# A change to a kernel

A Trainium2 kernel in raw Bass. Each change is traced through the code before it is run; then its result is given, and at the end why.

## The inputs

The reference program's inputs, by name, type and shape:

~~~text
L0_attn_x: float32 [2, 2048, 256]
L0_attn_qkv_w: float32 [768, 256]
L0_attn_qkv_b: float32 [768]
L0_attn_out_w: float32 [256, 256]
L0_attn_out_b: float32 [256]
L0_ffn_router_w0: float32 [256, 32]
L0_ffn_wg0: float32 [32, 256, 128]
L0_ffn_wu0: float32 [32, 256, 128]
L0_ffn_wd0: float32 [32, 128, 256]
L0_ffn_router_w1: float32 [256, 32]
L0_ffn_wg1: float32 [32, 256, 128]
L0_ffn_wu1: float32 [32, 256, 128]
L0_ffn_wd1: float32 [32, 128, 256]
L1_attn_Wq: float32 [256, 256]
L1_attn_Wk: float32 [256, 256]
L1_attn_Wv: float32 [256, 256]
L1_attn_Wb: float32 [256, 16]
L1_attn_Wg: float32 [256, 16]
L1_attn_Wo: float32 [256, 256]
L1_attn_bo: float32 [256]
L1_attn_ln1_g: float32 [256]
L1_attn_ln1_b: float32 [256]
L1_attn_ln2_g: float32 [256]
L1_attn_ln2_b: float32 [256]
L1_attn_w1: float32 [256, 1024]
L1_attn_b1: float32 [1024]
L1_attn_w2: float32 [1024, 256]
L1_attn_b2: float32 [256]
L1_ffn_norm_g: float32 [256]
L1_ffn_norm_b: float32 [256]
L1_ffn_slot_g: float32 [256]
L1_ffn_slot_b: float32 [256]
L1_ffn_scale: float32 [1]
L1_ffn_slot_embeds: float32 [16, 64, 256]
L1_ffn_Wg: float32 [16, 256, 512]
L1_ffn_bg: float32 [16, 512]
L1_ffn_Wu: float32 [16, 256, 512]
L1_ffn_bu: float32 [16, 512]
L1_ffn_Wd: float32 [16, 512, 256]
L1_ffn_bd: float32 [16, 256]
~~~

## The kernel

This version passes the check below. Parts that the changes do not touch are left out, as marked.

~~~python
from contextlib import ExitStack
import numpy as np
import concourse.bass as bass
from concourse import mybir
F32 = mybir.dt.float32
BF16 = mybir.dt.bfloat16
I32 = mybir.dt.int32
U32 = mybir.dt.uint32
ALU = mybir.AluOpType
ACT = mybir.ActivationFunctionType
X = mybir.AxisListType.X
P = 128
# ... lines 13 to 15 left out
S = 2048
T = B * S
NT = T // P
ST = S // P
# ... lines 20 to 29 left out
    def before(self, t, back=None):
        back = self.ahead if back is None else back
        return t * self.per + (self.ahead - back + 1) * self.per
class Transfers:
    def __init__(self, sems, per=1, soft=False):
        self.sems, self.per, self.primed, self.ring = sems, per, 0 if soft else 32, len(sems)
# ... lines 36 to 38 left out
    def at(self, t, p):
        step = 32 // self.ring
# ... lines 41 to 45 left out
    def before(self, t, p):
        step = 32 // self.ring
# ... lines 48 to 65 left out
class Semaphores:
# ... lines 67 to 72 left out
    def take(self, name, soft=False):
        if soft:
            return self.lasting.enter_context(self.nc.semaphore(name))
# ... lines 76 to 85 left out
class Phase:
    def __init__(self, nc, name, sems):
        self.nc, self.name, self.sems, self.ctx = nc, name, sems, ExitStack()
# ... lines 89 to 93 left out
    def sb(self, name, shape, dt=F32):
        return self.ctx.enter_context(self.nc.sbuf_tensor(f"{self.name}_{name}", shape, dt))
    def ps(self, name, shape, dt=F32):
        return self.ctx.enter_context(self.nc.psum_tensor(f"{self.name}_{name}", shape, dt))
# ... lines 98 to 118 left out
GP = GT * P
# ... lines 120 to 135 left out
def rope_tables():
# ... lines 137 to 141 left out
    both = np.stack([lay(cos), lay(sin)], axis=1)
# ... lines 143 to 289 left out
def phase_attention(nc, sems, qk_sb, v_sb, o_sb, ident, ident_bf, zeros, slots_x, slots_y, zeroed):
# ... lines 291 to 309 left out
    with Phase(nc, "att", sems) as ph:
# ... lines 311 to 385 left out
        def _(pool):
# ... lines 387 to 409 left out
            def split_keys(n, h, p):
# ... lines 411 to 424 left out
                pool.tensor_copy(ks[:, :, 1:6:4, :], ks[:, :, 0:1, :].to_broadcast([P, ST, 2, HD])).then_inc(split_k.sem, 1)
# ... lines 426 to 454 left out
            def step(n, h, p, j, left, first):
# ... lines 456 to 477 left out
        def _(pe):
# ... lines 479 to 505 left out
            def first_pass(n, p, i):
                tile, c = divmod(i, CH)
# ... lines 508 to 514 left out
            def score(n, p, j, q):
                chunk, group = divmod(j, GS)
# ... lines 517 to 523 left out
            def against_v(n, p, j):
                chunk, group = divmod(j, GS)
# ... lines 526 to 535 left out
            def step(n, h, p, j, left, first):
                c, g = divmod(j, GS)
# ... lines 538 to 546 left out
                if g == 1 and not (first and c == 0):
# ... lines 548 to 565 left out
                elif not first:
# ... lines 567 to 580 left out
            heads(step)(pe)
        @block.scalar
        def _(act):
# ... lines 584 to 600 left out
            def step(n, h, p, j, left, first):
                c, g = divmod(j, GS)
# ... lines 603 to 608 left out
                if g == 0 and not (first and c == 0):
# ... lines 610 to 625 left out
            heads(step)(act)
        @block.vector
        def _(v):
# ... lines 629 to 636 left out
            def reduce(n, p, i):
                tile, c = divmod(i, CH)
                v.wait_ge(max_scores.sem, max_scores.at(n, i + 1))
                v.tensor_reduce(maxes[:, p, tile, c:c + 1], ps_m[bank(p, i)][:, :], X, ALU.max).then_inc(reduced.sem, 1)
                if i % UI == UI - 1:
                    find_max(n, p, i // UI)
            def find_max(n, p, c):
                v.wait_ge(reduced.sem, reduced.at(n, (c + 1) * UI))
                v.wait_ge(max_split.sem, max_split.at(n, 4 * (c - 1)))
                v.tensor_reduce(neg_max[:, c % 2, :], maxes[:, p, c * WT:(c + 1) * WT, :], X, ALU.max,
                                negate=True).then_inc(max_found.sem, 1)
            def output(n, chunk):
                v.wait_ge(o_turned.sem, o_turned.at(n, chunk + 1))
                v.wait_ge(o_out.sem, o_out.at(n, 2 * chunk - 2))
                v.tensor_reduce(o_sum[:, chunk % 2, :, :],
                                ps_tro[:, :].rearrange("q (t g e) -> q t e g", t=WT, g=GK)[:, :, 0:HD + 1, :],
                                X, ALU.add).then_inc(o_summed.sem, 1)
            def step(n, h, p, j, left, first):
                c, g = divmod(j, GS)
# ... lines 656 to 658 left out
                if g == 1 and not (first and c == 0):
# ... lines 660 to 662 left out
            heads(step)(v)
            v.wait_ge(o_out.sem, o_out.at(2 * H - 1))
            v.reciprocal(sums[:, :, :], sums[:, :, :]).then_inc(divided, 1)
            v.wait_ge(divided, 1)
            out = o_sb[:, :, :].rearrange("q n (h d) -> q (n h) d", h=H)
            v.tensor_tensor(out, out, sums[:, :, :].rearrange("q n h -> q (n h)").unsqueeze(2).to_broadcast([P, NT * H, HD]),
                            ALU.mult).then_inc(divided, 1)
E = 32
G = 2
GE = G * E
TOPK = 2
HID = 128
SLOT_TILES = T * TOPK // P + E
SLOTS = SLOT_TILES * P
def phase_route(nc, sems, x, o_sb, out_w, out_b, routers, x1_sb, xn_sb, lg_sb, top_val, top_idx, ident):
    N = NT // GT
    with Phase(nc, "route", sems) as ph:
        w_in = ph.sb("w_in", [P, KD, D])
        w_t = ph.sb("w_t", [P, KD, D])
        r_w = ph.sb("r_w", [P, KD, GE])
# ... lines 683 to 698 left out
        ps_l = [ph.ps(f"ps_l{i}", [P, GT, 2 * GE]) for i in range(2)]
# ... lines 700 to 720 left out
        def _(sp):
# ... lines 722 to 724 left out
            for g, r in enumerate(routers):
                sp.dma_start(r_w[:, :, g * E:(g + 1) * E], r.rearrange("(k p) e -> p k e", p=P)).then_inc(consts_in, 16)
# ... lines 727 to 732 left out
        def _(pool):
# ... lines 734 to 738 left out
            def add_bias(t, p):
                pool.wait_ge(x_landed.sems[p], x_landed.at(t, p))
                pool.tensor_tensor(x_in[:, p, :, :], x_in[:, p, :, :], bias[:, :, :].to_broadcast([P, GT, D]), ALU.add).then_inc(x_b_ready.sem, 1)
# ... lines 742 to 746 left out
        def _(pe):
# ... lines 748 to 768 left out
            def route(t, p):
# ... lines 770 to 777 left out
                for i in range(GT):
                    for k in range(KD):
                        mm = pe.matmul(ps_l[p][:, i, 0:GE], turn_t[:, 1, k, i * P:(i + 1) * P], r_w[:, k, :], start=(k == 0), stop=(k == KD - 1))
# ... lines 781 to 783 left out
        def _(act):
# ... lines 785 to 799 left out
            def keep_x(t, p):
# ... lines 801 to 806 left out
                nc.scalar.copy(flat(xn_sb[:, bass.ds(t * GT, GT), :]), flat(xn[:, p, :, :])).then_inc(kept_xn.sem, 1)
            staged(act, N, fetch, keep_o, keep_x)
        @block.vector
        def _(v):
# ... lines 811 to 819 left out
            def top(t, p):
                v.wait_ge(routed.sem, routed.at(t))
                hold(v, gate)
                v.tensor_copy(lg_sb[:, bass.ds(t * GT, GT), :], ps_l[p][:, :, 0:GE]).then_inc(topped.sem, 1)
                v.wait_ge(topped.sem, topped.before(t, 1))
                hold(v, gate)
                for i in range(GT):
                    for g in range(G):
                        v.max(val8[:, i, g, :], ps_l[p][:, i, g * E:(g + 1) * E]).then_inc(topped.sem, 1)
                v.wait_ge(topped.sem, topped.at(t, 1 + G * GT))
                hold(v, gate)
                for i in range(GT):
                    for g in range(G):
                        v.max_index(idx8[:, i, g, :], val8[:, i, g, :], ps_l[p][:, i, g * E:(g + 1) * E]).then_inc(topped.sem, 1)
                v.wait_ge(topped.sem, topped.at(t, 1 + 2 * G * GT))
                hold(v, gate)
                v.tensor_copy(top_val[:, bass.ds(t * GT, GT), :, :].rearrange("q n g k -> q (n g) k"),
                              val8[:, :, :, 0:TOPK].rearrange("q n g k -> q (n g) k")).then_inc(topped.sem, 1)
# ... lines 838 to 844 stand in the diff
        iota_t = ph.sb("iota_t", [1, TE])
        idx_f = ph.sb("idx_f", [P, NT, G, TOPK])
# ... lines 847 to 858 stand in the diff
        tiles_i = ph.sb("tiles_i", [P, GE], I32)
        tiles_f = ph.sb("tiles_f", [P, GE])
        ones_f = ph.sb("ones_f", [P, E])
        ends = ph.sb("ends", [P, GE])
        starts = ph.sb("starts", [P, G, E])
        pos_f = ph.sb("pos_f", [P, NT, G, TOPK])
        past = ph.sb("past", [1, TE, E])
        count_f = ph.sb("count_f", [1, G, TE])
        ps_w = [ph.ps(f"ps_w{i}", [P, 512]) for i in range(NT * GE // 512)]
        ps_n = ph.ps("ps_n", [P, 512])
        made = ph.sem("made")
        step = ph.sem("step")
        exped = ph.sem("exped")
        counted = ph.sem("counted")
        n = {}
        block = ph.block()
        @block.vector
        def _(v):
            done = [0]
            def did(ins, name=None):
                ins.then_inc(step, 1)
                done[0] += 1
                if name:
                    n[name] = done[0]
            def settle():
# ... lines 884 to 892 stand in the diff
                                ALU.subtract))
            did(v.tensor_tensor(gap[:, :, :, :].rearrange("q t g k -> q (t g) k"),
                                top_val[:, :, :, :].rearrange("q t g k -> q (t g) k"),
                                top_val[:, :, :, 0:1].rearrange("q t g k -> q (t g) k").to_broadcast([P, NT * G, TOPK]),
                                ALU.subtract), "shifted")
            v.wait_ge(made, 6)
            for r in range(TOPK):
                did(v.tensor_tensor(hot[r][:, :, :, :].rearrange("q t g e -> q (t g) e"),
                                    top_idx[:, :, :, r:r + 1].rearrange("q t g k -> q (t g) k").to_broadcast([P, NT * G, E]),
                                    iota_e[:, :].unsqueeze(1).to_broadcast([P, NT * G, E]), ALU.is_equal))
# ... lines 903 to 928 stand in the diff
            did(v.tensor_copy(tiles_i[:, :], tiles_f[:, :]))
            settle()
            did(v.tensor_scalar(tiles_i[:, :], tiles_i[:, :], P.bit_length() - 1, None, ALU.logical_shift_right))
            settle()
            did(v.tensor_copy(tiles_f[:, :], tiles_i[:, :]))
            settle()
            for g in range(G):
                did(v.tensor_tensor_scan(ends[:, g * E:(g + 1) * E], ones_f[:, :], tiles_f[:, g * E:(g + 1) * E],
                                         0.0, ALU.mult, ALU.add))
            settle()
            did(v.tensor_tensor(starts[:, :, :].rearrange("q g e -> q (g e)"), ends[:, :], tiles_f[:, :], ALU.subtract))
# ... lines 940 to 945 stand in the diff
                                    iota_t[:, :].unsqueeze(2).to_broadcast([1, TE, E]), ALU.is_le))
                settle()
# ... lines 948 to 971 stand in the diff
            act.wait_ge(step, n["shifted"])
            nc.scalar.activation(work[:, :, :, :], work[:, :, :, :], ACT.Exp).then_inc(exped, 1)
            nc.scalar.activation(gap[:, :, :, :], gap[:, :, :, :], ACT.Exp).then_inc(exped, 1)
        @block.tensor
        def _(pe):
            pe.wait_ge(made, 6)
            pe.wait_ge(step, n["before"])
            pe.matmul(ps_n[:, 0:GE], ones[:, :], before[:, NT, :], start=True, stop=True).then_inc(counted, 1)
            NB = 512 // GE
            for i, ps in enumerate(ps_w):
                pe.matmul(ps[:, :], tri[:, :], both[:, i * NB:(i + 1) * NB, :].rearrange("q t e -> q (t e)"),
                          start=True, stop=False)
                mm = pe.matmul(ps[:, :], ones[:, :], before[:, i * NB:(i + 1) * NB, :].rearrange("q t e -> q (t e)"),
                               start=False, stop=True)
            mm.then_inc(counted, 1)
        @block.gpsimd
        def _(pool):
            pool.iota(iota_e[:, :], pattern=[[1, E]], base=0, channel_multiplier=0,
                      allow_small_or_imprecise_dtypes=True).then_inc(made, 1)
            pool.iota(iota_t[:, :], pattern=[[1, TE]], base=0, channel_multiplier=0,
                      allow_small_or_imprecise_dtypes=True).then_inc(made, 1)
            pool.memset(ones[:, :], 1.0).then_inc(made, 1)
            pool.memset(tri[:, :], 1.0).then_inc(made, 1)
            pool.wait_ge(made, 4)
# ... lines 996 to 1007 stand in the diff
    for n in range(rows // (2 * P)):
        sp.dma_start(view[n], zeros[:, 0:2 * D]).then_inc(zeroed, 16)
    for g in range(G):
        end = (g + 1) * (SLOTS + P)
        sp.dma_start(slots_y[end - P:end, :], zeros[:, 0:D]).then_inc(zeroed, 16)
ZEROINGS = G * (SLOTS + P) // (2 * P) + G
def load_gate_up(sp, w_gu, wg, wu, landed):
    for k in range(KD):
        for i, w in enumerate((wg, wu)):
            sp.dma_start(w_gu[:, k, :, i, :], w[:, k * P:(k + 1) * P, :].rearrange("e p h -> p e h")).then_inc(landed, 16)
CHUNK = 4
def phase_experts(nc, sems, g, w_gu, w_d, next_w_d, weights, next_down, w_landed, down_landed, xn_sb, pos, scattered,
                  slots_x, slots_y, tile_expert, ident):
    N = SLOT_TILES
    base = g * (SLOTS + P)
    with Phase(nc, f"experts{g}", sems) as ph:
# ... lines 1024 to 1034 left out
        chunk_landed = [ph.sem(f"chunk_landed{c}") for c in range(E // CHUNK if g else 0)]
# ... lines 1036 to 1048 left out
        def _(sp):
# ... lines 1050 to 1054 left out
            def load_chunk(c):
                own = slice(c * CHUNK, (c + 1) * CHUNK)
                for k in range(KD):
                    for i, w in enumerate((wg, wu)):
                        sp.dma_start(w_gu[:, k, own, i, :],
                                     w[own, k * P:(k + 1) * P, :].rearrange("e p h -> p e h")).then_inc(chunk_landed[c], 16)
            sp.wait_ge(scattered[g], 16 * SCATTERS)
            def load(t, p):
                sp.wait_ge(turned.sem, turned.at(t * GT - GT - 1))
                hold(sp, gate)
                sp.dma_start(xs[:, p * GT:(p + 1) * GT, :],
                             slots_x[bass.ds(t * GP + base, GP), :].rearrange("(n q) c -> q n c", q=P)).then_inc(x_landed.sems[p], 32)
                if g and isinstance(t, int) and t < 2:
                    for c in range(1) if t == 0 else range(1, E // CHUNK):
# ... lines 1069 to 1072 left out
                sp.dma_start(slots_y[bass.ds(t * GP + base, GP), :].rearrange("(n q) c -> q n c", q=P),
                             y[:, p * GT:(p + 1) * GT, :]).then_inc(stored.sems[p], 32)
            def idle(t, p):
                pass
            staged(sp, N // GT, load, idle, store)
            if not g:
                sp.wait_ge(scattered[1], 16 * SCATTERS)
                sp.dma_start(next_w_d[:, :, :], next_down.rearrange("e h d -> h e d")).then_inc(down_landed[1], 16)
            for t in (N // GT - 2, N // GT - 1):
                sp.wait_ge(stored.sems[t % 2], stored.at(t, t % 2))
        @block.gpsimd
# ... lines 1084 to 1090 stand in the diff
            for s in (turned, gated, h_turned, down):
                s.prime(pe)
            if not g:
                pe.wait_ge(w_landed, 16 * 2 * KD)
            pe.wait_ge(down_landed[g], 16)
            def expert(t):
                return pe.value_load(tile_expert[0:1, g, bass.ds(t, 1)], min_val=0, max_val=E - 1)
            def turn_x(t, p):
                pe.wait_ge(x_landed.sems[p // GT], x_landed.at_tile(t, p))
                for k in range(KD):
                    mm = pe.transpose(ps_t[p % 2][:, k * P:(k + 1) * P], xs[:, p, k * P:(k + 1) * P], ident[:, :])
                mm.then_inc(turned.sem, 1)
            def gate_up(t, p):
                e = expert(t)
                if g and isinstance(t, int) and t < E and t % CHUNK == 0:
# ... lines 1106 to 1121 left out
            staged(pe, N, turn_x, gate_up, turn_h, go_down, unroll=2 * GT, alone=E + 1 if g else None)
# ... lines 1123 to 1152 left out
def phase_combine(nc, sems, x1_sb, z_sb, weight, pos, slots_y, w_qkv, w_bg, ln_g, ln_b, proj, ident):
    HALVES = ((0, 512), (512, PW))
    N = NT // GT
    NY = G * TOPK
    with Phase(nc, "comb", sems) as ph:
# ... lines 1158 to 1207 left out
        def _(sp):
            stored.prime(sp)
            for i, w in enumerate(w_qkv):
                sp.dma_start(w_in[:, :, i * D:(i + 1) * D], w.rearrange("(k p) c -> p k c", p=P)).then_inc(consts_in, 16)
            for i, w in enumerate(w_bg):
# ... lines 1213 to 1226 left out
        def _(pool):
# ... lines 1228 to 1231 left out
            def fetch(t, tiles):
                p = t % 2
                pool.wait_ge(added.sem, added.before(t))
                for i in tiles:
                    for y in range(NY):
                        g, k = divmod(y, TOPK)
                        pool.indirect_dma_start(
                            out=y_in[:, p, i, y, :], out_offset=None, in_=slots_y,
                            in_offset=bass.IndirectOffsetOnAxis(ap=pos[:, t * GT + i, g, k:k + 1], axis=0)
# ... lines 1241 to 1260 left out
        def _(v):
# ... lines 1262 to 1264 left out
            for k in range(KD):
                v.tensor_scalar(w_s[:, k, :], w_in[:, k, :], g_col[:, k:k + 1], None, ALU.mult).then_inc(scaled, 1)
                v.tensor_copy(b_wide[:, k, :], b_col[:, k:k + 1].to_broadcast([P, P])).then_inc(scaled, 1)
# ... lines 1268 to 1291 left out
            def finish(t, p):
# ... lines 1293 to 1297 left out
                v.tensor_reduce(norm2[:, :], sq[:, :, :].rearrange("q n (h d) -> q (n h) d", h=H), X, ALU.add).then_inc(k_done.sem, 1)
# ... lines 1299 to 1301 left out
                v.reciprocal(inv_len[:, :], root0[:, :]).then_inc(k_done.sem, 1)
# ... lines 1303 to 1309 left out
                v.reciprocal(inv_len[:, :], length[:, :]).then_inc(k_done.sem, 1)
                v.wait_ge(k_done.sem, k_done.at(t, 7))
                k = pr[:, p, :, D:2 * D].rearrange("q n (h d) -> q n h d", h=H)
                v.tensor_tensor(k, k, inv_len[:, :].rearrange("q (n h) -> q n h", n=GT).unsqueeze(3).to_broadcast([P, GT, H, HD]),
# ... lines 1314 to 1342 left out
        def _(act):
            for s in (weights_at, kept, h_ready, root_k, sigmoid):
                s.prime(act)
            def fetch(t, p):
                act.wait_ge(added.sem, added.before(t))
                hold(act, gate)
                nc.scalar.copy(w_c[:, p, :], weight[:, bass.ds(t * GT, GT), :, :].rearrange("q n g k -> q (n g k)")).then_inc(weights_at.sem, 1)
            def keep(t, p):
# ... lines 1351 to 1355 left out
                nc.scalar.copy(flat(z_sb[:, bass.ds(t * GT, GT), :]), flat(z[:, p, :, :])).then_inc(kept.sem, 1)
# ... lines 1357 to 1372 left out
def phase_gram(nc, sems, proj, gram, factors, decay, gains, halves, ident):
    HC = P // 32
    with Phase(nc, "gram", sems) as ph:
# ... lines 1376 to 1430 left out
        def _(pool):
# ... lines 1432 to 1441 left out
            for r in range(2 * B):
# ... lines 1443 to 1451 left out
                for t in range(1, CL):
                    if t > 1:
                        pool.wait_ge(decays.sem, decays.at(r, 2 * (t - 1)))
                    pool.tensor_tensor(decay[:, r, 0:t, :, t], decay[:, r, 0:t, :, t - 1],
                                       g[:, p, :, t].unsqueeze(1).to_broadcast([P, t, HR]), ALU.mult).then_inc(decays.sem, 1)
                    pool.tensor_tensor(gains[:, r, t, :, 0:t], gains[:, r, t - 1, :, 0:t],
                                       g[:, p, :, t].unsqueeze(2).to_broadcast([P, HR, t]), ALU.mult).then_inc(decays.sem, 1)
# ... lines 1459 to 1514 left out
        def _(v):
            for s in (halved, selected):
                s.prime(v)
            v.tensor_reduce(by_block[:, :], ident[:, :].rearrange("q (n i) -> q n i", i=CL), X, ALU.add).then_inc(set_up, 1)
            v.wait_ge(set_up, 1)
            for e in range(2):
                v.tensor_reduce(halves[:, e:e + 1], by_block[:, e:CPT:2], X, ALU.add).then_inc(set_up, 1)
# ... lines 1522 to 1535 left out
def phase_lanes(nc, sems, gram, decay, gains, t_p):
    ROUNDS = 2 * B
    with Phase(nc, "lanes", sems) as ph:
# ... lines 1539 to 1573 left out
        def _(v):
# ... lines 1575 to 1581 left out
            for r in range(ROUNDS):
# ... lines 1583 to 1589 left out
                for t in range(1, CL):
# ... lines 1591 to 1595 left out
                    v.tensor_reduce(t_t[:, p, 0:t, :, t], terms, X, ALU.add, negate=True).then_inc(t_ts.sem, 1)
def phase_mix(nc, sems, proj, t_p, factors, halves, w_q, gam_col, u_o, k_end, ident):
    LOADS = 4
    HALF = H // 2
    with Phase(nc, "mix", sems) as ph:
# ... lines 1601 to 1637 left out
        def place(h):
# ... lines 1639 to 1674 left out
        def _(pool):
# ... lines 1676 to 1678 left out
            pool.tensor_copy(ends_wide[:, :, :, :], ends[:, :, :].unsqueeze(3).to_broadcast([P, B, H, HD])).then_inc(ends_wid, 1)
# ... lines 1680 to 1702 left out
        def _(pe):
# ... lines 1704 to 1711 left out
            def first(t, p):
# ... lines 1713 to 1743 left out
        def _(act):
            for s in (wide_t, wide_p, x_kept, w_q_kept):
                s.prime(act)
            def widen(p, places, done):
                for e in range(2):
                    nc.scalar.activation(wide[:, p % 2, places, e, :], tp_in[:, p, places, :], ACT.Copy, scale=halves[:, e:e + 1]).then_inc(done.sem, 1)
# ... lines 1750 to 1789 left out
def phase_chain(nc, sems, w_q, gam_col, halves, u_o, k_end, o_dram, ident):
    N = NCB // CB
    SETS = B * KD
    with Phase(nc, "chain", sems) as ph:
# ... lines 1794 to 1801 left out
        ps_w = ph.ps("ps_w", [P, 4, GP])
# ... lines 1803 to 1856 left out
        def _(pool):
# ... lines 1858 to 1861 left out
            def fetch(t, p):
# ... lines 1863 to 1865 left out
                for s in range(SETS):
# ... lines 1867 to 1869 left out
                    pool.tensor_tensor(fade[:, p, s, :, :], eye[:, :].unsqueeze(1).to_broadcast([P, CB, 32]),
                                       gam_col[:, half, own].unsqueeze(2).to_broadcast([P, CB, 32]), ALU.mult).then_inc(fetched.sem, 1)
# ... lines 1872 to 1909 left out
        def _(v):
            for s in us + states:
                s.prime(v)
            v.tensor_copy(own_half[:, :, :], halves[:, :].unsqueeze(2).to_broadcast([P, 2, HD])).then_inc(cleared, 1)
# ... lines 1914 to 1917 left out
            def chunks(t, p):
                v.wait_ge(u_landed.sems[p], u_landed.at(t, p))
                v.wait_ge(stored.sems[p], stored.before(t, p))
                for c in range(CB):
                    for b in range(B):
                        own = slice(64 * b, 64 * b + 64)
                        v.wait_ge(w_s[b].sem, w_s[b].at(t, c + 1))
                        v.tensor_tensor(u[own, p, c, :].rearrange("q (j x) -> q j x", j=4), u_in[own, p, c, :].rearrange("q (j x) -> q j x", j=4),
                                        ps_w[own, :, 0:32], ALU.subtract).then_inc(us[b].sem, 1)
# ... lines 1927 to 1934 left out
def phase_mlp(nc, sems, o_dram, x_sb, z_sb, wo, bo, ln_g, ln_b, w1, b1, w2, b2, norm_g, norm_b, ident):
    N = NT // GT
    with Phase(nc, "mlp", sems) as ph:
# ... lines 1938 to 2090 left out
        def _(v):
# ... lines 2092 to 2100 left out
            def first(t, p):
# ... lines 2102 to 2104 left out
                v.tensor_tensor(flat(y[:, p, :, :]), flat(ps_y[:, :, :]), flat(z_sb[:, bass.ds(t * GT, GT), :]), ALU.add).then_inc(ys.sem, 1)
                v.wait_ge(ys.sem, ys.at(t, 1))
                v.tensor_tensor(y[:, p, :, :], y[:, p, :, :], rows[:, 0:1, :].to_broadcast([P, GT, D]), ALU.add).then_inc(ys.sem, 1)
# ... lines 2108 to 2110 left out
            def last(t, p):
# ... lines 2112 to 2122 left out
        def _(pool):
# ... lines 2124 to 2133 left out
            def first(t, p):
# ... lines 2135 to 2140 left out
                pool.tensor_tensor(base[:, p, :, :], base[:, p, :, :], rows[:, 1:2, :].to_broadcast([P, GT, D]), ALU.add).then_inc(bases.sem, 1)
            def last(t, p):
# ... lines 2143 to 2145 left out
                pool.tensor_tensor(xn[:, p, :, :], xn[:, p, :, :], rows[:, 2:3, :].to_broadcast([P, GT, D]), ALU.mult).then_inc(affine.sem, 1)
                pool.wait_ge(affine.sem, affine.at(t, 1))
                hold(pool, gate)
                pool.tensor_tensor(z_sb[:, bass.ds(t * GT, GT), :], xn[:, p, :, :], rows[:, 3:4, :].to_broadcast([P, GT, D]), ALU.add).then_inc(affine.sem, 1)
# ... lines 2150 to 2152 left out
NS = SE * SPE
# ... lines 2154 to 2156 left out
def phase_soft_turn(nc, sems, xf_sb, xf_t, slot_embeds, slot_g, slot_b, scale, bg, bu, se_t, bias_cols, ident):
    N = NT // GT
    with Phase(nc, "sturn", sems) as ph:
# ... lines 2160 to 2170 left out
        ps = [ph.ps(f"ps{i}", [P, KD, GP]) for i in range(2)]
# ... lines 2172 to 2244 left out
        def _(pool):
# ... lines 2246 to 2253 left out
            for a in range(HALVES):
                pool.wait_ge(norm.sem, norm.at(a))
                pool.tensor_tensor(sn[:, a], sn[:, a], rows[:, 0:1, :].to_broadcast([P, GT, D]), ALU.mult).then_inc(affine.sem, 1)
                pool.wait_ge(affine.sem, affine.at(a, 1))
                pool.tensor_tensor(sn[:, a], sn[:, a], rows[:, 1:2, :].to_broadcast([P, GT, D]), ALU.add).then_inc(affine.sem, 1)
def spread_column(pe, out, wide, ident):
    return pe.matmul(out, wide, ident[:, :], start=True, stop=True)
def phase_slot_stats(nc, sems, xf_t, se_t, neg_max, inv_sum, logits_t, ident):
    TB = S // GP
    with Phase(nc, "sstat", sems) as ph:
# ... lines 2264 to 2268 left out
        total = ph.sb("total", [P, 2, 1])
        wide = ph.sb("wide", [P, 2, 2, P])
        ps = [ph.ps(f"ps{i}", [P, GP]) for i in range(TB)]
# ... lines 2272 to 2319 left out
        def _(pool):
# ... lines 2321 to 2326 left out
            def widen(t, p, b):
# ... lines 2328 to 2330 left out
                pool.tensor_copy(wide[:, p, 0, :], neg_col[:, p, :].to_broadcast([P, P])).then_inc(widened.sem, 1)
                pool.tensor_copy(wide[:, p, 1, :], inv_col[:, p, :].to_broadcast([P, P])).then_inc(widened.sem, 1)
            per_sequence(pool, fetch, idle, widen)
        @block.vector
        def _(v):
            for s in (maxima, inverted):
                s.prime(v)
            def find_max(t, p, b):
                v.wait_ge(kept.sem, kept.at(t))
                hold(v, gate)
                v.tensor_reduce(max_col[:, p, :], logit[:, p, :, :].rearrange("q i c -> q (i c)"), X, ALU.max).then_inc(maxima.sem, 1)
# ... lines 2342 to 2344 left out
            def invert(t, p, b):
                v.wait_ge(sums.sem, sums.at(t))
                v.reciprocal(inv_col[:, p, :], total[:, p, :]).then_inc(inverted.sem, 1)
            per_sequence(v, find_max, invert)
        @block.scalar
        def _(act):
# ... lines 2351 to 2357 left out
            def add_up(t, p, b):
# ... lines 2359 to 2364 left out
                nc.scalar.activation(tile, tile, ACT.Exp,
                                     bias=neg_col[:, p, :], accum_out=total[:, p, :]).then_inc(sums.sem, 1)
# ... lines 2367 to 2372 left out
def phase_dispatch(nc, sems, xf_sb, xf_t, se_t, neg_max, inv_sum, slots, token_neg_max, token_inv_sum):
    NB = NS // GP
    with Phase(nc, "disp", sems) as ph:
# ... lines 2376 to 2381 left out
        total = ph.sb("total", [P, 2, 1])
# ... lines 2383 to 2396 left out
        def per_sequence(eng, *stages):
            for b in range(B):
                staged(eng, ST, *[lambda t, p, s=s: s(t, p, b) for s in stages], first=b * ST)
# ... lines 2400 to 2414 left out
        def _(pe):
            for s in (logits, added):
                s.prime(pe)
            def multiply(t, p, b):
# ... lines 2419 to 2421 left out
                for n in range(NB):
# ... lines 2423 to 2426 left out
            def add(t, p, b):
                first, last = [isinstance(t, int) and t == b * ST + n for n in (0, ST - 1)]
                pe.wait_ge(xs_ready.sem, xs_ready.at(t))
                pe.wait_ge(exps.sem, exps.at(t))
                if first and b:
                    pe.wait_ge(slots_kept, KD * b)
                for k in range(KD):
                    for n in range(NB):
                        mm = pe.matmul(ps_s[:, k, n * GP:(n + 1) * GP], xs[:, p, k * P:(k + 1) * P],
                                       probs[:, p, n * GP:(n + 1) * GP], start=first, stop=last)
# ... lines 2437 to 2439 left out
        def _(v):
            for s in (shifts, maxima, inverted):
                s.prime(v)
            def shift(t, p, b):
# ... lines 2444 to 2446 left out
                v.tensor_reduce(max_col[:, p, :], ps_l[p][:, :], X, ALU.max).then_inc(maxima.sem, 1)
# ... lines 2448 to 2454 left out
            def invert(t, p, b):
                v.wait_ge(sums.sem, sums.at(t))
                hold(v, gate)
                v.reciprocal(token_inv_sum[:, bass.ds(t, 1)], total[:, p, :]).then_inc(inverted.sem, 1)
            for b in range(B):
                staged(v, ST, *[lambda t, p, s=s: s(t, p, b) for s in (shift, invert)], first=b * ST)
# ... lines 2461 to 2465 left out
        def _(act):
            for s in (exps, sums):
                s.prime(act)
            def exponent(t, p, b):
# ... lines 2470 to 2474 left out
                nc.scalar.activation(ps_l[p][:, :], ps_l[p][:, :], ACT.Exp, bias=neg_col[:, p, :],
                                     accum_out=total[:, p, :]).then_inc(sums.sem, 1)
# ... lines 2477 to 2483 left out
def phase_soft_experts(nc, sems, slots, bias_cols, buffers, weights, landed, bd, slots_out, logit, logits_t, logits_in):
    wg_sb, wu_sb, wd_sb = buffers
    with Phase(nc, "sexp", sems) as ph:
# ... lines 2487 to 2503 left out
        def _(sp):
# ... lines 2505 to 2508 left out
            for i in range(2):
                sp.dma_start(bd_sb[i * SPE:(i + 1) * SPE, :, :],
                             bd.rearrange("(j i) d -> i j d", i=2)[i:i + 1].to_broadcast([SPE, JT, D])).then_inc(bd_in, 16)
            staged(sp, SE - RING, load, first=RING, unroll=RING)
# ... lines 2513 to 2579 left out
def phase_soft_combine(nc, sems, x_sb, logit, logits_t, logits_in, slots_out, token_neg_max, token_inv_sum, out, ident):
# ... lines 2581 to 2583 left out
    with Phase(nc, "scomb", sems) as ph:
# ... lines 2585 to 2604 left out
        def per_sequence(eng, *stages):
            for b in range(B):
                staged(eng, N // B, *[lambda t, p, s=s: s(t, p, b) for s in stages], first=b * (N // B))
# ... lines 2608 to 2620 left out
        def _(pool):
            widened.prime(pool)
            def widen(t, p):
                pool.wait_ge(spread.sem, spread.before(t))
                hold(pool, gate)
                pool.tensor_copy(wide[:, p, :, :], token_neg_max[:, bass.ds(t * GT, GT)].unsqueeze(2).to_broadcast([P, GT, P])).then_inc(widened.sem, 1)
# ... lines 2627 to 2665 left out
        def _(v):
            for s in (shifts, summed):
                s.prime(v)
            def shift(t, p, b):
                v.wait_ge(row_kept.sem, row_kept.at(t))
                v.wait_ge(logits_in.sems[p], logits_in.at(t, p))
                for i in range(JP):
                    pair = logit[:, p, i * JG:(i + 1) * JG, :]
                    v.tensor_tensor(pair, pair, row[:, p:p + 1, :].to_broadcast([P, JG, GP]), ALU.add).then_inc(shifts.sem, 1)
# ... lines 2675 to 2683 left out
def two_layers(nc, t, out):
    scratch = {}
    for name, shape in (("slots_x", [G * (SLOTS + P), D]), ("slots_y", [G * (SLOTS + P), D]), ("proj", [T, PW]),
                        ("gram", [T, 2 * H * CL]), ("t_p", [T, 2, 2, LW]), ("factors", [T, 2, H]),
                        ("u_o", [T, 2, D]), ("k_end", [T, D]), ("delta_out", [T, D]), ("logits_t", [NT // GT, JT, P, GP])):
        scratch[name] = nc.dram_tensor(name, shape, F32, kind="Internal").ap()
    slots_x, slots_y, proj, gram, t_p, factors, u_o, k_end, delta_out, logits_t = scratch.values()
# ... lines 2691 to 2694 left out
    with ExitStack() as sems, ExitStack() as whole:
        def held(ctx, name, shape, dt=F32):
            return ctx.enter_context(nc.sbuf_tensor(name, shape, dt))
        set_up, zeroed = [sems.enter_context(nc.semaphore(n)) for n in ("set_up", "zeroed")]
        scattered = [sems.enter_context(nc.semaphore(f"scattered{g}")) for g in range(G)]
# ... lines 2700 to 2703 left out
        layer = sems.enter_context(Semaphores(nc, sems))
        with Phase(nc, "id", layer) as ph:
            identity(nc, ph, ident)
        z_sb = held(whole, "z_sb", [P, NT, D])
        with ExitStack() as ctx:
# ... lines 2709 to 2711 left out
            phase_qkv(nc, layer, x, t["L0_attn_qkv_w"], t["L0_attn_qkv_b"], t["rope"], qk_sb, v_sb, ident)
# ... lines 2713 to 2718 left out
            phase_attention(nc, layer, qk_sb, v_sb, z_sb, ident, ident_bf, zeros, slots_x, slots_y, zeroed)
        x_sb = held(whole, "x_sb", [P, NT, D])
        weight = held(whole, "weight", [P, NT, G, TOPK])
        pos = held(whole, "pos", [P, NT, G, TOPK], U32)
        tile_expert = held(whole, "tile_expert", [1, G, SLOT_TILES + 1], U32)
        with ExitStack() as ctx:
            w_gu = held(ctx, "w_gu", [P, KD, E, 2, HID])
            experts = [[t[f"L0_ffn_{n}{g}"] for n in ("wg", "wu", "wd")] for g in range(G)]
            with nc.Block() as block:
                @block.sync
                def _(sp):
                    load_gate_up(sp, w_gu, *experts[0][:2], w_landed)
            with ExitStack() as routed:
                lg_sb = held(routed, "lg_sb", [P, NT, GE])
                top_val = held(routed, "top_val", [P, NT, G, TOPK])
# ... lines 2734 to 2740 stand in the diff
                              slots_x, slots_y, tile_expert, ident)
        phase_combine(nc, layer, x_sb, z_sb, weight, pos, slots_y, attn1("Wq", "Wk", "Wv"), attn1("Wb", "Wg"),
                      *attn1("ln1_g", "ln1_b"), proj, ident)
        layer.clear()
        with ExitStack() as ctx:
            halves = held(ctx, "halves", [P, 2])
            with ExitStack() as lanes:
                decay = held(lanes, "decay", [P, 2 * B, CL, HR, CL])
                gains = held(lanes, "gains", [P, 2 * B, CL, HR, CL])
                phase_gram(nc, layer, proj, gram, factors, decay, gains, halves, ident)
                phase_lanes(nc, layer, gram, decay, gains, t_p)
            w_q = held(ctx, "w_q", [P, KD, NC, 2, CL])
            gam_col = held(ctx, "gam_col", [P, KD, NC])
            phase_mix(nc, layer, proj, t_p, factors, halves, w_q, gam_col, u_o, k_end, ident)
            layer.clear()
            phase_chain(nc, layer, w_q, gam_col, halves, u_o, k_end, delta_out, ident)
        phase_mlp(nc, layer, delta_out, x_sb, z_sb, *attn1("Wo", "bo", "ln2_g", "ln2_b", "w1", "b1", "w2", "b2"),
# ... lines 2758 to 2764 left out
        phase_soft_turn(nc, layer, z_sb, xf_t, soft["slot_embeds"], soft["slot_g"], soft["slot_b"], soft["scale"],
                        soft["bg"], soft["bu"], se_t, bias_cols[:, :, :, :], ident)
        with ExitStack() as ctx:
# ... lines 2768 to 2770 left out
            landed = Transfers([layer.take(f"soft_landed{p}") for p in range(RING)], 3, soft=True)
# ... lines 2772 to 2776 left out
            with ExitStack() as dispatching:
                neg_max = held(dispatching, "neg_max", [P, B * NS])
                inv_sum = held(dispatching, "inv_sum", [P, B * NS])
                phase_slot_stats(nc, layer, xf_t, se_t, neg_max, inv_sum, logits_t, ident)
                phase_dispatch(nc, layer, z_sb, xf_t, se_t, neg_max, inv_sum, slots, token_neg_max, token_inv_sum)
            logit = xf_t[:, :, :].rearrange("q p (j c) -> q p j c", j=JT)
            logits_in = Transfers([layer.take(f"logits_in{p}", soft=True) for p in range(2)], soft=True)
            slots_out = z_sb[:, 0:B * JT, :].rearrange("q (b j) d -> q b j d", b=B)
            phase_soft_experts(nc, layer, slots, bias_cols, buffers, weights, landed, soft["bd"], slots_out,
                               logit, logits_t, logits_in)
        phase_soft_combine(nc, layer, x_sb, logit, logits_t, logits_in, slots_out, token_neg_max, token_inv_sum, out, ident)
# ... lines 2788 to 2801 left out
~~~

## The check

Each version is built for the chip and then run in the instruction-level simulator with its race detector on. The run must end, and the outputs must be finite and agree with the reference within bounds. A version can fail by a data race, a semaphore race, a deadlock, NaN or inf, wrong values, a read of memory that it has not written, or a refusal by the build. The simulator fills memory that was never written with NaN and refuses most reads of bytes that still belong to an earlier tile.

## Change 1, to the kernel above

~~~diff
--- before.py
+++ after.py
@@ -838,7 +838,7 @@
                 v.tensor_copy(top_idx[:, bass.ds(t * GT, GT), :, :].rearrange("q n g k -> q (n g) k"),
                               idx8[:, :, :, 0:TOPK].rearrange("q n g k -> q (n g) k")).then_inc(topped.sem, 1)
             staged(v, N, normalise, top)
-def phase_slots(nc, sems, lg_sb, top_val, top_idx, weight, pos, tile_expert):
+def phase_slots(nc, sems, lg_sb, top_val, top_idx, weight, pos, tile_expert, xn_sb, slots_x, scattered):
     TE = SLOT_TILES + 1
     with Phase(nc, "slots", sems) as ph:
         iota_e = ph.sb("iota_e", [P, E])
@@ -847,12 +847,10 @@
         hot = [ph.sb(f"hot{r}", [P, NT, G, E]) for r in range(TOPK)]
         both = ph.sb("both", [P, NT, GE], BF16)
         before = ph.sb("before", [P, NT + 1, GE], BF16)
-        again = ph.sb("again", [P, GE * NT], BF16)
-        by_expert = ph.sb("by_expert", [P, GE * NT], BF16)
-        running = ph.sb("running", [P, GE * NT], BF16)
         tri = ph.sb("tri", [P, P], BF16)
         ones = ph.sb("ones", [P, P], BF16)
         work = ph.sb("work", [P, NT, G, E])
+        place = ph.sb("place", [P, NT, G, E])
         gap = ph.sb("gap", [P, NT, G, TOPK])
         total = ph.sb("total", [P, NT, G, 1])
         inverse = ph.sb("inverse", [P, NT, G, 1])
@@ -884,9 +882,6 @@
                 v.wait_ge(step, done[0])
             did(v.memset(before[:, 0, :], 0.0))
             did(v.memset(ones_f[:, :], 1.0))
-            did(v.memset(again[:, :], 1.0))
-            settle()
-            did(v.memset(again[:, :].rearrange("q (e t) -> q e t", t=NT)[:, :, 0:1], 0.0))
             did(v.tensor_tensor(work[:, :, :, :].rearrange("q t g e -> q (t g) e"),
                                 lg_sb[:, :, :].rearrange("q t (g e) -> q (t g) e", g=G),
                                 top_val[:, :, :, 0:1].rearrange("q t g k -> q (t g) k").to_broadcast([P, NT * G, E]),
@@ -903,26 +898,10 @@
             settle()
             did(v.tensor_tensor(both[:, :, :], hot[0][:, :, :, :].rearrange("q t g e -> q t (g e)"),
                                 hot[1][:, :, :, :].rearrange("q t g e -> q t (g e)"), ALU.add))
-            did(v.tensor_tensor(by_expert[:, :].rearrange("q (e t) -> q t e", t=NT), hot[0][:, :, :, :].rearrange("q t g e -> q t (g e)"),
-                                hot[1][:, :, :, :].rearrange("q t g e -> q t (g e)"), ALU.add))
-            settle()
-            did(v.tensor_tensor_scan(running[:, :], again[:, :], by_expert[:, :], 0.0, ALU.mult, ALU.add))
-            settle()
-            did(v.tensor_copy(before[:, 1:NT + 1, :], running[:, :].rearrange("q (e t) -> q t e", t=NT)), "before")
-            v.wait_ge(exped, 2)
-            did(v.tensor_reduce(total[:, :, :, :].rearrange("q t g a -> q (t g) a"),
-                                work[:, :, :, :].rearrange("q t g e -> q (t g) e"), X, ALU.add))
-            settle()
-            did(v.reciprocal(inverse[:, :, :, :].rearrange("q t g a -> q (t g) a"),
-                             total[:, :, :, :].rearrange("q t g a -> q (t g) a")))
-            settle()
-            did(v.tensor_scalar(inverse[:, :, :, :].rearrange("q t g a -> q (t g a)"),
-                                inverse[:, :, :, :].rearrange("q t g a -> q (t g a)"), 1.0 / G, None, ALU.mult))
-            settle()
-            did(v.tensor_tensor(weight[:, :, :, :].rearrange("q t g k -> q (t g) k"),
-                                gap[:, :, :, :].rearrange("q t g k -> q (t g) k"),
-                                inverse[:, :, :, :].rearrange("q t g a -> q (t g) a").to_broadcast([P, NT * G, TOPK]),
-                                ALU.mult))
+            for t in range(NT):
+                settle()
+                did(v.tensor_tensor(before[:, t + 1, :], before[:, t, :], both[:, t, :], ALU.add))
+            n["before"] = done[0]
             v.wait_ge(counted, 1)
             did(v.tensor_scalar(tiles_f[:, :], ps_n[:, 0:GE], 1.0, float(P - 1), ALU.max, ALU.add))
             settle()
@@ -940,6 +919,24 @@
             settle()
             for g in range(G):
                 did(v.tensor_scalar(starts[:, g, :], starts[:, g, :], float(P), float(g * (SLOTS + P)), ALU.mult, ALU.add))
+            NB = 512 // GE
+            v.wait_ge(counted, 2)
+            for i, ps in enumerate(ps_w):
+                did(v.tensor_tensor(place[:, i * NB:(i + 1) * NB, :, :].rearrange("q t g e -> q t (g e)"),
+                                    ps[:, :].rearrange("q (t e) -> q t e", t=NB),
+                                    starts[:, :, :].rearrange("q g e -> q (g e)").unsqueeze(1).to_broadcast([P, NB, GE]),
+                                    ALU.add))
+            settle()
+            for r in range(TOPK):
+                did(v.tensor_tensor(hot[r][:, :, :, :].rearrange("q t g e -> q (t g e)"),
+                                    hot[r][:, :, :, :].rearrange("q t g e -> q (t g e)"),
+                                    place[:, :, :, :].rearrange("q t g e -> q (t g e)"), ALU.mult))
+            settle()
+            for r in range(TOPK):
+                did(v.tensor_reduce(pos_f[:, :, :, r:r + 1].rearrange("q t g a -> q (t g) a"),
+                                    hot[r][:, :, :, :].rearrange("q t g e -> q (t g) e"), X, ALU.add))
+            settle()
+            did(v.tensor_copy(pos[:, :, :, :], pos_f[:, :, :, :]), "pos")
             for g in range(G):
                 settle()
                 did(v.tensor_tensor(past[:, :, :], ends[0:1, g * E:(g + 1) * E].unsqueeze(1).to_broadcast([1, TE, E]),
@@ -948,24 +945,20 @@
                 did(v.tensor_reduce(count_f[:, g, :], past[:, :, :], X, ALU.add))
             settle()
             did(v.tensor_scalar(tile_expert[:, :, :], count_f[:, :, :], float(E - 1), None, ALU.min))
-            NB = 512 // GE
-            v.wait_ge(counted, 2)
-            for i, ps in enumerate(ps_w):
-                did(v.tensor_tensor(work[:, i * NB:(i + 1) * NB, :, :].rearrange("q t g e -> q t (g e)"),
-                                    ps[:, :].rearrange("q (t e) -> q t e", t=NB),
-                                    starts[:, :, :].rearrange("q g e -> q (g e)").unsqueeze(1).to_broadcast([P, NB, GE]),
-                                    ALU.add))
+            v.wait_ge(exped, 2)
+            did(v.tensor_reduce(total[:, :, :, :].rearrange("q t g a -> q (t g) a"),
+                                work[:, :, :, :].rearrange("q t g e -> q (t g) e"), X, ALU.add))
             settle()
-            for r in range(TOPK):
-                did(v.tensor_tensor(hot[r][:, :, :, :].rearrange("q t g e -> q (t g e)"),
-                                    hot[r][:, :, :, :].rearrange("q t g e -> q (t g e)"),
-                                    work[:, :, :, :].rearrange("q t g e -> q (t g e)"), ALU.mult))
+            did(v.reciprocal(inverse[:, :, :, :].rearrange("q t g a -> q (t g) a"),
+                             total[:, :, :, :].rearrange("q t g a -> q (t g) a")))
             settle()
-            for r in range(TOPK):
-                did(v.tensor_reduce(pos_f[:, :, :, r:r + 1].rearrange("q t g a -> q (t g) a"),
-                                    hot[r][:, :, :, :].rearrange("q t g e -> q (t g) e"), X, ALU.add))
+            did(v.tensor_scalar(inverse[:, :, :, :].rearrange("q t g a -> q (t g a)"),
+                                inverse[:, :, :, :].rearrange("q t g a -> q (t g a)"), 1.0 / G, None, ALU.mult))
             settle()
-            did(v.tensor_copy(pos[:, :, :, :], pos_f[:, :, :, :]), "pos")
+            did(v.tensor_tensor(weight[:, :, :, :].rearrange("q t g k -> q (t g) k"),
+                                gap[:, :, :, :].rearrange("q t g k -> q (t g) k"),
+                                inverse[:, :, :, :].rearrange("q t g a -> q (t g) a").to_broadcast([P, NT * G, TOPK]),
+                                ALU.mult))
             settle()
         @block.scalar
         def _(act):
@@ -996,12 +989,15 @@
             pool.affine_select(out=tri[:, :], in_=tri[:, :], compare_op=ALU.is_gt, fill=0.0, base=0,
                                pattern=[[1, P]], channel_multiplier=-1).then_inc(made, 1)
             pool.nop().then_inc(made, 1)
-def scatter_tokens(pool, g, xn_sb, pos, slots_x, scattered):
-    for t in range(NT):
-        for r in range(TOPK):
-            pool.indirect_dma_start(out=slots_x, out_offset=bass.IndirectOffsetOnAxis(ap=pos[:, t, g, r:r + 1], axis=0),
-                                    in_=xn_sb[:, t, :], in_offset=None).then_inc(scattered, 16)
+            pool.wait_ge(step, n["pos"])
+            scatter_tokens(pool, 0, 0, SCATTERS_EARLY, xn_sb, pos, slots_x, scattered[0])
+def scatter_tokens(pool, g, first, last, xn_sb, pos, slots_x, scattered):
+    for i in range(first, last):
+        t, r = divmod(i, TOPK)
+        pool.indirect_dma_start(out=slots_x, out_offset=bass.IndirectOffsetOnAxis(ap=pos[:, t, g, r:r + 1], axis=0),
+                                in_=xn_sb[:, t, :], in_offset=None).then_inc(scattered, 16)
 SCATTERS = NT * TOPK
+SCATTERS_EARLY = 14
 def zero_slots(nc, sp, zeros, slots_x, slots_y, zeroed):
     rows = slots_x.shape[0]
     view = slots_x.rearrange("(n p r) c -> n p (r c)", p=P, r=2)
@@ -1084,7 +1080,7 @@
         def _(pool):
             if g == 0:
                 for to in range(G):
-                    scatter_tokens(pool, to, xn_sb, pos, slots_x, scattered[to])
+                    scatter_tokens(pool, to, 0 if to else SCATTERS_EARLY, SCATTERS, xn_sb, pos, slots_x, scattered[to])
                 pool.wait_ge(scattered[G - 1], 16 * SCATTERS)
         @block.tensor
         def _(pe):
@@ -2734,7 +2730,7 @@
                 top_idx = held(routed, "top_idx", [P, NT, G, TOPK])
                 phase_route(nc, layer, x, z_sb, t["L0_attn_out_w"], t["L0_attn_out_b"],
                             [t[f"L0_ffn_router_w{g}"] for g in range(G)], x_sb, z_sb, lg_sb, top_val, top_idx, ident)
-                phase_slots(nc, layer, lg_sb, top_val, top_idx, weight, pos, tile_expert)
+                phase_slots(nc, layer, lg_sb, top_val, top_idx, weight, pos, tile_expert, z_sb, slots_x, scattered)
             w_d = [held(ctx, "w_d", [P, E, D]), z_sb]
             for g in range(G):
                 phase_experts(nc, layer, g, w_gu, w_d[g], w_d[1], experts[g], experts[1][2], w_landed, down_landed, z_sb, pos, scattered,
~~~

### Trace

1. Hunks in the diff's order.
 - `phase_slots` signature: gains `xn_sb, slots_x, scattered`.
 - Tiles: `again`, `by_expert`, `running` (BF16, `[P, GE * NT]`) go; `place` (`[P, NT, G, E]`, F32) comes.
 - Vector start: two memsets of `again` and the `settle()` between them go.
 - Vector middle: the scan into `running` and the copy into `before` become a loop of `NT` adds; the softmax-weight block leaves this place; `n["before"]` is set by hand.
 - After `starts`: the position block (`place`, `hot`, `pos_f`, `pos`) moves up, ahead of the `past`/`tile_expert` loop, and uses `place` in place of `work`.
 - Vector tail: the weight block (`exped`, `total`, `inverse`, `weight`) now stands last.
 - Pool in `phase_slots`: waits for `step` at `n["pos"]` and issues `SCATTERS_EARLY` scatters on `scattered[0]`.
 - `scatter_tokens`: flat index range `first..last`; constant 14.
 - `phase_experts` pool: `to == 0` starts at 14.
 - Caller: passes `z_sb, slots_x, scattered`.

2. Signature and names. The caller passes `z_sb, slots_x, scattered` in the order `xn_sb, slots_x, scattered`. `scattered[0]` is one semaphore of the caller's list. `SCATTERS_EARLY` is a module constant defined below the function but read only when it runs. `n` is the local dict, filled while the vector body is traced, ahead of the gpsimd body in the text, so `n["pos"]` is set by then, just as the scalar and tensor bodies use `n["shifted"]` and `n["before"]`. Closed.

3. Space. The removed tiles take 3 * `GE * NT` * 2 = 6 * 64 * NT bytes per partition; `place` takes 4 * 64 * NT. The phase shrinks, and no PSUM tile is added.

4. Vector start. Remaining order: memset `before[:, 0, :]`, memset `ones_f`, subtract into `work`, subtract into `gap` ("shifted", 4). None of these four reads what another writes. After `v.wait_ge(made, 6)` come the two `is_equal` into `hot`, making 6, and `settle()` waits for all 6. Did the removed `settle()` protect anything else? `before[:, 0, :]` and `ones_f` are read only after that later settle. Closed. The scalar wait at 4 counts increments from one strictly FIFO queue, with the `is_equal` increments behind it.

5. The `before` loop. Trip t = 0: `settle()` waits for `both`; then `before[:, 1, :] = before[:, 0, :] + both[:, 0, :]`. Trip 1: `settle()` waits for trip 0, reads row 1, writes row 2. Last trip: writes row NT, the last of the tile's `NT + 1` rows. So row t holds the sum over tiles before t, as the shifted copy of the scan gave. Is BF16 enough? One token tile adds 0 or 1 per partition and expert, since the two top indices differ, so the value is at most NT = B * 16. BF16 holds integers exactly to 256, which covers B up to 16; B itself is on a left-out line, but the old code also stored these same values in BF16 `before`. It is an elementwise add, not a reduction.
 `n["before"] = done[0]` equals the count after the last add, so PE's `pe.wait_ge(step, n["before"])` covers all rows. The next vector instruction waits on `counted`, which PE raises only after that. Closed.

6. The moved position block. The lines in order are now:
 `settle()`
 `did(v.tensor_scalar(starts[:, g, :], starts[:, g, :], float(P), float(g * (SLOTS + P)), ALU.mult, ALU.add))` for g = 0, 1
 `v.wait_ge(counted, 2)`
 `did(v.tensor_tensor(place[...], ps[:, :]..., starts[:, :, :]...to_broadcast([P, NB, GE]), ALU.add))`.
 Who orders the read of `starts` behind its last writes? Let the count before the two scalings be c. `settle()` waits for `step` >= c, which covers only the earlier subtraction into `starts`. The scalings raise `step` to c+1 and c+2. No wait for c+2 stands before the first add into `place`.
 Could `counted` at 2 serve? PE raises the second increment after its matmuls, which wait for `made` 6 and `step` at `n["before"]`. That count lies well before c: the `tiles_f`, `tiles_i`, `ends` and `starts` instructions come after it. PE may therefore have reached 2 long before the scalings issue, and its increment says nothing of them.
 Could queue order serve? VectorE is a strict FIFO, but the Trainium skill's VectorE page warns that the drain after each op does not make a same-engine read-after-write safe without a semaphore, with stale reads measured. An intervening instruction removed the staleness there; g = 0's scaling has one behind it, but g = 1's scaling stands directly in front of the first add, with only a wait between, and that wait is not on its completion.
 In the old order the `for g` loop over `past` came between, and its first line `settle()` waited for c+2. Moving the block above that loop took away that cover. Finding: an unordered read of `starts[:, 1, :]`, and by the semaphores alone of both halves.

7. Rest of that block. The adds write separate slices of `place`; `settle()` follows; the two `hot` multiplies, `settle()`, two reduces into different `pos_f` columns, `settle()`, copy to `pos`. Each dependent pair is covered. Operands: the add takes one PSUM input, `ps`, and one SBUF input, within the one-PSUM-input rule. `place` is written in full (i covers NT / NB banks) before it is read.

8. Is `work` safe? The old code overwrote `work` with positions after `exped`; now `work` keeps the exponentials until the tail's reduce, after `v.wait_ge(exped, 2)`. `weight` is the last write and the final `settle()` covers it. Closed.

9. The `past` loop begins with `settle()`, and the reduce, the `min` into `tile_expert` and the two inner settles are unchanged. Closed.

10. Early scatters. Pool waits for `step` >= `n["pos"]`, which includes the `pos` copy's own increment. `pos` is not written again. Source `z_sb` was written by ScalarE in `phase_route`, a block that has ended; attention's last write into `z_sb` also reaches other engines of the next block with no printed wait, so the block end carries that order.
 Target `slots_x`: the zeroing must be complete. The wait on `zeroed` is on a left-out line, and that part stays open; the pool body of `phase_experts` is printed whole and has none, and neither does `phase_slots`.

11. Range and counts. i = 0..13 gives t = 0..6, r = 0, 1. `phase_experts` issues 14 to `SCATTERS` for `to == 0`, and 0 to `SCATTERS` for `to == 1`: all `16 * SCATTERS` increments still reach `scattered[0]`. `sp.wait_ge(scattered[g], 16 * SCATTERS)` therefore still waits for the whole set. `w_d[1]` overwrites `z_sb` only after that wait for g = 0 and the one on `scattered[1]`. Closed.

12. Weighing. The recurrence, the counts and the scatter split close on printed lines; the `zeroed` order is open but only possible. The missing wait between the scaling of `starts` and the adds into `place` is in the program on every schedule, and a race detector meets it before the early scatters run. The forecast is a data race on `starts` in VectorE's own queue.

Verdict before the run: it fails with a data race (chance of passing: 6 in 100).

### Result

The version failed with a data race.

~~~text
RaceCondition: Single-core race (core 0)
READ(slots_starts) without proper synchronization with prior op WRITE(slots_starts) which is DVE instruction #2815, but this READ is only synchronized with DVE instructions through #2814.
Prior Instruction I-6960 : DVE TensorScalarPtr wait:S[slots_step]>=46 out=[dt.float32@slots_starts_set:[[64, 128], [1, 32]]] in=[dt.float32@slots_starts_set:[[64, 128], [1, 32]], 128, 0] op0=AluOpType.mult reverse0=False op1=AluOpType.add reverse1=False apply_transpose=False is_tensor_scalar_addr=False is_scalar_tensor_tensor=False is_tensor_tensor_scan=False negate_second_output=False  update:S[slots_step]++1
Current Instruction I-6963 : DVE TensorTensor wait:S[slots_counted]>=2 out=[dt.float32@slots_place_set:[[2048, 128], [1, 512]]] in=[dt.float32@slots_ps_w0_set:[[512, 128], [1, 512]], dt.float32@slots_starts_set:[[64, 128], [0, 8], [1, 64]]] op=AluOpType.add  update:S[slots_step]++1
~~~

## Trying a fix

Step 6 found this fault. I-6960, waiting for `slots_step` 46 (c there), is the g = 0 scaling, DVE #2815; I-6963 is the first add into `place`, holding only `slots_counted` 2. A `settle()` between scalings and adds must supply the wait for 48.

~~~diff
--- before.py
+++ after.py
@@ -921,4 +921,5 @@
                 did(v.tensor_scalar(starts[:, g, :], starts[:, g, :], float(P), float(g * (SLOTS + P)), ALU.mult, ALU.add))
             NB = 512 // GE
+            settle()
             v.wait_ge(counted, 2)
             for i, ps in enumerate(ps_w):
~~~

The new `settle()` waits for both scalings before any add reads `starts`, without changing a count or a tile. VectorE waits only on its own earlier increments, so no cycle arises. The risk is a hidden fault in the early scatters: the wait on `zeroed` is on a left-out line, and 14 scatters now start before the phase ends. That wait likely precedes this phase, so a pass is expected. Chance of passing: 85 in 100.

The patched version passed the check.

The pass confirms that the wait for 48 cures the fault, since it covers both scalings and nothing later; the patched version was not run on a chip. All hunks of the change stay, and the adds give up only the overlap that was the race. The forecast's "likely precedes this phase", about the wait on `zeroed`, was a guess at left-out lines. The pass agrees with it but does not show where that wait stands.

## Why change 1 failed

A read must be ordered behind the write it depends on, even in one engine's queue: the race detector asks for it, and the Trainium skill's VectorE page says the drain does not make a same-engine read-after-write safe without a semaphore.

Before the change, the `settle()` that opens the `past` loop stood between the scalings of `starts` and the adds. The later `settle()` calls in that loop and the one after it covered the pair too, and the change moved the adds ahead of all of them. Whether this pair reads stale on a chip was not tested.

The trace in hindsight. Step 6 decided it, with "No wait for c+2 stands before the first add into `place`" and its ruling that both halves lack cover "by the semaphores alone". Step 10 rested on left-out lines for `zeroed`, and on a block-end order that is not printed. The patched version keeps the early scatters and passes, so that doubt closes for the check, not for a chip.

To carry over. When a block is moved ahead of code that holds waits, check whether those waits covered the block's inputs, same-engine writes included, and whether any wait still in front of the block is on a count raised only after those writes have completed.
